# A change to a kernel

A Trainium2 kernel in raw Bass. Each change is traced through the code before it is run; then its result is given, and at the end why.

## The inputs

The reference program's inputs, by name, type and shape:

~~~text
x: float32 [12500, 16]
src: int32 [412500]
dst: int32 [412500]
edge_attr_16: float32 [412500, 16]
edge_attr_8: float32 [412500, 8]
node_vec1: float32 [12500, 1]
L0_gnn_W1: float32 [16, 256]
L0_gnn_b1: float32 [256]
L0_gnn_W2: float32 [256, 256]
L0_gnn_b2: float32 [256]
L0_gnn_root: float32 [16, 16]
L0_gnn_bias: float32 [16]
L0_gnn_gamma: float32 [16]
L0_gnn_beta: float32 [16]
L1_gnn_W_msg_tp: float32 [16, 8, 16]
L1_gnn_W_msg_lin: float32 [16, 16]
L1_gnn_W_upd_tp: float32 [16, 16, 16]
L1_gnn_W_upd_lin: float32 [16, 16]
~~~

## The kernel

This version passes the check below. Parts that the changes do not touch are left out, as marked.

~~~python
import math
from contextlib import ExitStack, contextmanager
import numpy as np
import concourse.bass as bass
from concourse import mybir
P = 128
D = 16
T = 8
GE = P * T
W = 2
WIDE = 4
ACT_TILES = 3
RING = 4
AHEAD = 3
TP = T - WIDE
TABLES = TP + 1
HR = P // D
HI = 2 * HR
# ... lines 19 to 25 left out
def need(engine, sem, count):
    if isinstance(count, int) and count <= 0:
        return
    engine.wait_ge(sem, count)
def each(engine, count, body, head=2, tail=0):
# ... lines 31 to 38 left out
def each_ring(engine, count, body, ring=4):
# ... lines 40 to 67 left out
class Shapes:
    def __init__(self, n, e):
        self.N, self.E = n, e
        self.FULL = e // GE
        self.G = 2 * math.ceil((self.FULL + 1) / 2)
# ... lines 73 to 80 left out
        self.LC = 2 * math.ceil(math.ceil(n / HI) / 4)
        self.LO = math.ceil(n / HI)
        assert self.LC <= 512 and HI * self.LO <= n + P
def build(nc, x, src, dst, ea16, ea8, W1, b1, W2, b2, root, bias, gamma, beta,
          Wmsg, Wmsg_lin, Wupd, Wupd_lin, out):
    S = Shapes(x.shape[0], src.shape[0])
    with ExitStack() as ctx:
        def sb(name, shape, dt, c=ctx):
            return c.enter_context(nc.sbuf_tensor(name, shape, dt))
# ... lines 90 to 106 left out
        k.iota = sb("iota", [P, W * P], bf16)
# ... lines 108 to 144 left out
def setup(nc, S, k, sem, src, dst, x, W1, b1, W2, b2, root, bias, gamma, beta):
    G, chunks = S.G, S.chunks
    CH = len(chunks)
    with ExitStack() as c:
        def sb(name, shape, dt):
            return c.enter_context(nc.sbuf_tensor(name, shape, dt))
# ... lines 151 to 168 left out
        ps_s = [ps(f"ps_s{i}") for i in range(2)]
# ... lines 170 to 209 left out
        def _(pool):
# ... lines 211 to 222 left out
            pool.iota(iota_i[:, :], pattern=[[1, W * P]], base=0, channel_multiplier=0).then_inc(cst, 1)
            pool.iota(pidx_i[:, :], pattern=[[0, 1]], base=0, channel_multiplier=1).then_inc(cst, 1)
            pool.iota(k.weight[:, :].bitcast(i32), pattern=[[0, 1]], base=(187 << 23),
# ... lines 226 to 243 left out
        def _(v):
            link = chain(v, dve)
            v.wait_ge(cst, 6)
            v.tensor_copy(k.iota[:, :], iota_i[:, :])
# ... lines 248 to 266 left out
            def spread_in(i):
                n = chunks[i][1]
                need(v, spread, i - 1)
                v.tensor_tensor(diag[i % 2][0:n, :, 0:n],
                                k.ident[0:n, 0:n].unsqueeze(1).broadcast_to([n, 4, n]),
                                vals[0:n, i, :].unsqueeze(2).broadcast_to([n, 4, n]), ALU.mult
                                ).then_inc(diag_ready, 1)
            def spread_out(i):
                g0, n = chunks[i]
                v.wait_ge(spread, i + 1)
                y = ps_s[i % 2]
# ... lines 278 to 285 left out
            def body(ch, s, use):
# ... lines 287 to 289 left out
                v.tensor_tensor(k.agg[:, bass.ds(ch * T, T), :], y[:, :, D:2 * D],
                                k.bias[:, :].unsqueeze(1).broadcast_to([P, T, D]), ALU.add
# ... lines 292 to 324 left out
        def _(a):
# ... lines 326 to 343 left out
            for i, (g0, n) in enumerate(chunks):
                a.wait_ge(tr_s, i + 1)
                for h in range(2):
                    last = a.activation(k.src[:, g0:g0 + n, 4 * h:4 * h + 4],
                                        ps_s[h][:, :, 0:n].rearrange("p t g -> p g t"), ACT.Copy)
                last.then_inc(ev_s, 1)
        @block.tensor
        def _(pe):
# ... lines 352 to 355 left out
            for i, (g0, n) in enumerate(chunks):
                pe.wait_ge(s_flt, i + 1)
                need(pe, ev_s, i)
                for t in range(T):
                    last = pe.transpose(ps_s[t // 4][:, t % 4, 0:n], flt[1][i][:, t::T], k.ident[0:n, 0:n])
# ... lines 361 to 369 left out
            for i, (g0, n) in enumerate(chunks):
                pe.wait_ge(diag_ready, i + 1)
                need(pe, vals_out, i - 1)
                pe.matmul(ps_s[i % 2][:, :, 0:n], k.ones[0:n, :], diag[i % 2][0:n, :, 0:n],
# ... lines 374 to 376 left out
        def sb(name, shape, dt):
            return c.enter_context(nc.sbuf_tensor(name, shape, dt))
        self.S, self.k = S, k
# ... lines 380 to 388 left out
        S, k = self.S, self.k
# ... lines 390 to 419 left out
def clear_tables(engine, S, k, zeroed):
    n = S.N * D // 125
    per = [(s, min(512, n - s)) for s in range(0, n, 512)]
    for t in range(TP):
# ... lines 424 to 427 left out
    engine.wait_ge(zeroed, 16 * TP * (len(per) + 1))
class Norm:
    def __init__(self, nc, S, sem, c, name):
        def sb(n, shape):
            return c.enter_context(nc.sbuf_tensor(f"{name}_{n}", shape, f32))
# ... lines 433 to 436 left out
    def vector(self, v, link, x, h):
        def over(t):
            return t[:, :].unsqueeze(2).broadcast_to(self.shape)
# ... lines 440 to 455 left out
        self.S, self.k_src, self.weights, self.width = S, src, weights, width
# ... lines 457 to 503 left out
def layer0(nc, S, k, sem, c, ea16, n_passes):
    G = S.G
    def sb(name, shape, dt):
        return c.enter_context(nc.sbuf_tensor(name, shape, dt))
# ... lines 508 to 534 left out
    with nc.Fori(0, n_passes) as _:
        with nc.Block() as block:
# ... lines 537 to 562 left out
            def _(a):
# ... lines 564 to 567 left out
                def edges_hi(g, s, use):
                    a.wait_ge(ea_in[s], 16 * (use + 1))
                    need(a, q["e_turned"], g)
                    a.activation(ea_parts[:, :, 0:3, :],
                                 ea[s][:, :, :].unsqueeze(2).broadcast_to([P, T, 3, D]),
                                 ACT.Copy).then_inc(q["e_hi"], 1)
                def edges_mid(g):
                    a.wait_ge(q["e_res"], g + 1)
                    a.activation(ea_parts[:, :, 3:5, :],
                                 ea_res[:, :, :].unsqueeze(2).broadcast_to([P, T, 2, D]),
# ... lines 578 to 683 left out
            def _(v):
                link = chain(v, q["l0_dve"])
                set_windows(v, link, k, S.B, W)
                link(v.scalar_tensor_tensor(k.rel[:, :, :],
                                            k.win[:, :].unsqueeze(2).broadcast_to([P, G, T]), float(-P),
# ... lines 689 to 700 left out
                def unit(g, r, u, lap):
# ... lines 702 to 706 left out
                    v.tensor_tensor(prod[u % 2][:, :, :, :], ps_w[u][:, :, :, :],
                                    xg[r][:, 2 * u:2 * u + 2, 0:D].unsqueeze(2).broadcast_to([P, 2, D, D]),
# ... lines 709 to 728 left out
                def one_hot(g, s, tiles):
                    if tiles[0] == 0:
                        need(v, q["scattered"], g - 1)
                    for t in tiles:
                        last = v.tensor_scalar(hot[s][:, t, :], k.iota[:, :],
# ... lines 734 to 778 left out
def between(nc, S, k, sem, c, Wmsg, Wmsg_lin, Wupd_lin):
    def sb(name, shape, dt=f32):
        return c.enter_context(nc.sbuf_tensor(name, shape, dt))
# ... lines 782 to 816 left out
    def _(v):
        link = chain(v, n["bt_dve"])
        valid = k.valid[:, :].unsqueeze(2).broadcast_to([P, S.BP, D])
        def over(t):
            return t[:, :].unsqueeze(1).broadcast_to([P, S.BP, D])
# ... lines 822 to 839 left out
        norm.vector(v, link, k.x, k.h)
        v.sem_inc(n["h1_ready"], 1)
        link(v.tensor_tensor(k.x[:, :, :], k.x[:, :, :], k.h[:, :, :], ALU.add))
        def body(c_, s, use):
            for j in range(2):
                piece, b0 = c_ * 2 + j, c_ * T + 4 * j
                v.wait_ge(n["q_hi"], piece + 1)
                need(v, n["q_lo"], piece - 1)
                y = lin.bank(s, j)[:, :].rearrange("p (b w) -> p b w", w=P)
                v.tensor_tensor(res[j][:, :, :], y, k.Q[:, bass.ds(b0, 4), 0, :],
                                ALU.subtract).then_inc(lin.taken, 1)
            for j in range(2):
                piece, b0 = c_ * 2 + j, c_ * T + 4 * j
                v.wait_ge(n["q_mid"], piece + 1)
                v.tensor_tensor(k.Q[:, bass.ds(b0, 4), 2, :], res[j][:, :, :],
                                k.Q[:, bass.ds(b0, 4), 1, :], ALU.subtract).then_inc(n["q_lo"], 1)
        each(v, S.NC, body, head=2 + S.NC % 2)
    @block.scalar
    def _(a):
        a.wait_ge(n["bd_in"], 16 * T)
        a.activation(bd_msg[:, :, :].rearrange("p b (h j) -> p b h j", j=J),
                     bd_jh[:, :, :].rearrange("p b (j h) -> p b h j", j=J),
                     ACT.Copy).then_inc(n["bd_turned"], 1)
        a.wait_ge(n["bn_var"], 1)
        a.activation(mean[:, :], var[:, :], ACT.Sqrt).then_inc(n["bn_sd"], 1)
        norm.scalar(a)
        def parts(c_, s, use):
            if not isinstance(c_, int) or c_ + 1 < S.NC:
                lin.copy(a, c_ + 1, 1 - s)
            for j in range(2):
                piece, b0 = c_ * 2 + j, c_ * T + 4 * j
                a.wait_ge(lin.done, piece + 1)
                y = lin.bank(s, j)[:, :].rearrange("p (b w) -> p b w", w=P)
                a.activation(k.Q[:, bass.ds(b0, 4), 0, :], y, ACT.Copy).then_inc(n["q_hi"], 1)
            for j in range(2):
                piece, b0 = c_ * 2 + j, c_ * T + 4 * j
                a.wait_ge(lin.taken, piece + 1)
                a.activation(k.Q[:, bass.ds(b0, 4), 1, :], res[j][:, :, :], ACT.Copy).then_inc(n["q_mid"], 1)
        lin.copy(a, 0, 0)
        each(a, S.NC, parts, head=3 - S.NC % 2, tail=1)
    @block.tensor
    def _(pe):
        for r in range(2):
            pe.wait_ge(n["bn_part"], r + 1)
            pe.matmul(ps_m[:, r, :], k.ones[:, :], sums[:, :], start=True, stop=True).then_inc(n["bn_sum"], 1)
        pe.wait_ge(n["bd_turned"], 1)
        pe.wait_ge(n["h1_ready"], 1)
        lin.tensor(pe, k.ident[:, :])
def layer1(nc, S, k, sem, c, ea8, n_passes):
    G, J = S.G, ea8.shape[1]
    NORM = float(1.0 / np.float32(np.sqrt(D * J)))
    def sb(name, shape, dt):
        return c.enter_context(nc.sbuf_tensor(name, shape, dt))
    def ps(name, shape, dt=f32):
        return c.enter_context(nc.psum_tensor(name, shape, dt))
    ea = [sb(f"e8_{s}", [P, T, J], f32) for s in range(2)]
    dst_row = [sb(f"dst_row{s}", [P, GE], i16) for s in range(2)]
    src_row = [sb(f"src_row{s}", [P, TP, P], i16) for s in range(2)]
    hotT = [sb(f"hotT{s}", [P, GE], bf16) for s in range(2)]
    same = [sb(f"same{s}", [P, TP, P], bf16) for s in range(2)]
    q_win = [sb(f"q_win{s}", [P, 3 * P], bf16) for s in range(2)]
    node_id = sb("node_id", [P, G], f32)
    prod = [sb(f"prod1_{s}", [P, 4, D, J], f32) for s in range(2)]
    pre = [sb(f"pre{s}", [P, T, D], f32) for s in range(2)]
    msg = [sb(f"msg1_{s}", [P, T, D], f32) for s in range(2)]
    msg_res = sb("msg1_res", [P, TP, D], f32)
    NP = 3 * D + 1
    parts = [sb(f"parts1_{s}", [P, TP, 3 * (D + 1)], bf16) for s in range(2)]
    halves = [sb(f"halves{s}", [P, WIDE, D, 2], f32r) for s in range(2)]
    def part_of(s, a):
        return parts[s][:, :, :].rearrange("p t (f a) -> p t f a", a=3)[:, :, 0:D, a]
    total = [sb(f"total{s}", [P, TP, D], f32) for s in range(2)]
    gap = sb("gap", [P, G, TP], f32)
    row_f = [sb(f"row_f{s}", [P, TP], f32) for s in range(2)]
    row = [sb(f"row{s}", [P, TP], i32) for s in range(2)]
    ps_q = [ps(f"ps_q1{u}", [P, 4, D, J]) for u in range(2)]
    ps_s = [ps(f"ps_s1{s}", [P, T, 64]) for s in range(2)]
    iota_col = sb("iota_col", [P, 2 * S.LC], i16)
    src_i = sb("src_int", [P, G, WIDE], i32)
    src_col = sb("src_col", [P, G, WIDE], f32)
# ... lines 920 to 926 stand in the diff
    ps_wide = ps("ps_wide", [P, 4, 512])
    names = ("l1_dve l1_tables hotT_ready same_ready gathered mult1 red1 silu_ready n_hi n_res n_mid n_lo "
             "summed total_ready rowf_ready row_ready scatters_begun "
             "half_hi half_lo mask_ready col_ready squared col_ready_act place_ready wide_done acc_added").split()
    q = {n: sem(n) for n in names}
    in_sems = {n: [sem(f"{n}{s}") for s in range(2)] for n in ("e8_in", "drow_in", "srow_in", "win_in")}
    added = [sem(f"sum_added{t}") for t in range(TP)]
    weights_set, tables_dve, iota_set = sem("weights_set"), sem("tables_dve"), sem("iota_set")
    with ExitStack() as c_:
        first_windows(nc, k, sem, c_, "l1", k.first_node)
    with nc.Block() as block:
        @block.gpsimd
        def _(pool):
            pool.iota(iota_col[:, :], pattern=[[1, 2 * S.LC]], base=0, channel_multiplier=0).then_inc(iota_set, 1)
            pool.wait_ge(iota_set, 1)
        @block.vector
        def _(v):
            link = chain(v, tables_dve)
            v.memset(acc[:, :, :], 0.0)
            v.tensor_scalar(gap[:, :, :], k.src[:, :, 0:TP], k.trash[:, 0:1], None, ALU.subtract)
            link(v.tensor_copy(src_i[:, :, :], k.src[:, :, TP:]))
            link(v.tensor_scalar(src_i[:, :, :], src_i[:, :, :], int(math.log2(HI)), None,
                                 ALU.arith_shift_right))
            link(v.tensor_copy(src_col[:, :, :], src_i[:, :, :]))
            v.tensor_scalar_mul(minus_col[:, :, :], src_col[:, :, :], -1.0)
            link(v.scalar_tensor_tensor(src_r[:, :, :], src_col[:, :, :], float(-HI), k.src[:, :, TP:],
                                        ALU.mult, ALU.add))
            for s in range(2):
                v.tensor_copy(parts[s][:, :, 3 * D:NP], k.weight[:, :].unsqueeze(1).broadcast_to([P, TP, 1])
                              ).then_inc(weights_set, 1)
            v.wait_ge(weights_set, 2)
    with nc.Fori(0, n_passes) as _:
        with nc.Block() as block:
            @block.sync
            def _(sp):
                sp.wait_ge(q["l1_tables"], 1)
                def load(g, s, use):
                    e0 = min(g * GE, S.E - GE) if isinstance(g, int) else g * GE
                    need(sp, q["mult1"], (g - 1) * 2)
                    need(sp, q["hotT_ready"], g - 1)
                    need(sp, q["same_ready"], g - 1)
                    need(sp, q["gathered"], (g - 1) * 2)
                    at = sp.value_load(k.win_i[0:1, bass.ds(g, 1)], min_val=0, max_val=P * (S.BP - 1))
                    sp.dma_start(q_win[s][:, :], k.q_rows[bass.ds(at, P), :]
                                 ).then_inc(in_sems["win_in"][s], 16)
                    sp.dma_start(ea[s][:, :, :].rearrange("p t f -> p (t f)"),
                                 ea8[bass.ds(e0, GE), :].rearrange("(p t) f -> p (t f)", t=T)
                                 ).then_inc(in_sems["e8_in"][s], 16)
                    sp.dma_start(dst_row[s][:, :],
                                 k.dst_rows[bass.ds(g, 1), :].broadcast_to([P, GE])
                                 ).then_inc(in_sems["drow_in"][s], 16)
                    sp.dma_start(src_row[s][:, 0:TP, :].rearrange("p t f -> p (t f)"),
                                 k.src_rows[bass.ds(g, 1), 0:TP * P].broadcast_to([P, TP * P])
                                 ).then_inc(in_sems["srow_in"][s], 16)
                each(sp, G, load, tail=2)
            @block.vector
            def _(v):
                link = chain(v, q["l1_dve"])
                set_windows(v, link, k, P * (S.BP - 1), P)
                link(v.tensor_scalar(node_id[:, :], k.win[:, :], k.pidx[:, 0:1], None, ALU.add))
                v.sem_inc(q["l1_tables"], 1)
                def one_hot(g, s, use):
                    v.wait_ge(in_sems["drow_in"][s], 16 * (use + 1))
                    need(v, q["gathered"], (g - 1) * 2)
                    v.tensor_scalar(hotT[s][:, :], dst_row[s][:, :], node_id[:, bass.ds(g, 1)], None,
                                    ALU.is_equal).then_inc(q["hotT_ready"], 1)
                def same_source(g, s, use):
                    v.wait_ge(in_sems["srow_in"][s], 16 * (use + 1))
                    need(v, q["summed"], g - 1)
                    for t in range(TP):
                        last = v.tensor_scalar(same[s][:, t, :], src_row[s][:, t, :],
                                               k.src[:, bass.ds(g, 1), t:t + 1].rearrange("p g t -> p (g t)"),
                                               None, ALU.is_equal)
                    last.then_inc(q["same_ready"], 1)
                def unit(g, s, u, use):
                    n = g * 2 + u
                    if u == 0:
                        v.wait_ge(in_sems["e8_in"][s], 16 * (use + 1))
                    v.wait_ge(q["gathered"], n + 1)
                    need(v, q["red1"], n - 1)
                    v.tensor_tensor(prod[u][:, :, :, :], ps_q[u][:, :, :, :],
                                    ea[s][:, 4 * u:4 * u + 4, :].unsqueeze(2).broadcast_to([P, 4, D, J]),
                                    ALU.mult).then_inc(q["mult1"], 1)
                def sum_unit(g, s, u):
                    n = g * 2 + u
                    v.wait_ge(q["mult1"], n + 1)
                    if u == 0:
                        need(v, q["silu_ready"], g - 1)
                    v.tensor_reduce(pre[s][:, 4 * u:4 * u + 4, :],
                                    prod[u][:, :, :, :], X,
                                    ALU.add).then_inc(q["red1"], 1)
                def residue(g, s):
                    v.wait_ge(q["n_hi"], g + 1)
                    need(v, q["n_lo"], g)
                    v.tensor_tensor(msg_res[:, :, :], msg[s][:, 0:TP, :], part_of(s, 0),
                                    ALU.subtract).then_inc(q["n_res"], 1)
                def half_low(g, s):
                    v.wait_ge(q["half_hi"], g + 1)
                    need(v, q["place_ready"], g - 1)
                    v.tensor_tensor(halves[s][:, :, :, 1], msg[s][:, TP:, :],
                                    halves[s][:, :, :, 0].bitcast(f32), ALU.subtract).then_inc(q["half_lo"], 1)
                def low(g, s):
                    v.wait_ge(q["n_mid"], g + 1)
                    v.tensor_tensor(part_of(s, 2), msg_res[:, :, :], part_of(s, 1),
                                    ALU.subtract).then_inc(q["n_lo"], 1)
                def columns(g, s):
                    need(v, q["wide_done"], g - 1)
                    for w in range(WIDE - ACT_TILES):
                        last = v.tensor_scalar(
                            hot_col[s][:, w, :, :].rearrange("p a b -> p (a b)"),
                            iota_col[:, :], src_col[:, bass.ds(g, 1), w], None, ALU.is_equal)
                    last.then_inc(q["col_ready"], 1)
# ... lines 1039 to 1052 stand in the diff
                    v.wait_ge(q["summed"], g + 1)
                    need(v, q["row_ready"], g - 1)
                    v.scalar_tensor_tensor(row_f[s][:, 0:TP], ps_s[s][:, 0:TP, D], k.weight25[:, 0:1],
                                           gap[:, bass.ds(g, 1), 0:TP].rearrange("p g t -> p (g t)"),
                                           ALU.is_lt, ALU.mult).then_inc(q["rowf_ready"], 1)
                one_hot(0, 0, 0)
                same_source(0, 0, 0)
                def body(g, s, use):
                    ahead = not isinstance(g, int)
                    unit(g, s, 0, use)
                    if ahead or g >= 1:
                        residue(g - 1, 1 - s)
                    sum_unit(g, s, 0)
                    if ahead or g + 1 < G:
                        one_hot(g + 1, 1 - s, use if s == 0 else use + 1)
                    unit(g, s, 1, use)
                    if ahead or g >= 1:
                        low(g - 1, 1 - s)
                        half_low(g - 1, 1 - s)
                    sum_unit(g, s, 1)
                    if ahead or g >= 2:
                        rows_to(g - 2, s)
                    if ahead or g >= 1:
                        place(g - 1, 1 - s)
                    if ahead or g >= 1:
                        columns(g - 1, 1 - s)
                    if ahead or g + 1 < G:
                        same_source(g + 1, 1 - s, use if s == 0 else use + 1)
                each(v, G, body, head=4, tail=2)
# ... lines 1082 to 1090 stand in the diff
                                ALU.add).then_inc(q["acc_added"], 1)
                v.wait_ge(q["acc_added"], 1)
            @block.scalar
            def _(a):
                def silu(g, s):
                    a.wait_ge(q["red1"], g * 2 + 2)
                    need(a, q["n_res"], g - 1)
                    need(a, q["half_lo"], g - 1)
                    a.activation(msg[s][:, :, :], pre[s][:, :, :], ACT.Silu,
                                 scale=NORM).then_inc(q["silu_ready"], 1)
                def hi(g, s):
                    a.wait_ge(q["silu_ready"], g + 1)
                    need(a, q["summed"], g - 1)
                    a.activation(part_of(s, 0), msg[s][:, 0:TP, :], ACT.Copy).then_inc(q["n_hi"], 1)
                def half_high(g, s):
                    a.wait_ge(q["silu_ready"], g + 1)
                    need(a, q["place_ready"], g - 1)
                    a.activation(halves[s][:, :, :, 0], msg[s][:, TP:, :], ACT.Copy).then_inc(q["half_hi"], 1)
                def mid(g, s):
                    a.wait_ge(q["n_res"], g + 1)
                    a.activation(part_of(s, 1), msg_res[:, :, :], ACT.Copy).then_inc(q["n_mid"], 1)
                def total_out(g, s):
                    a.wait_ge(q["rowf_ready"], g + 1)
                    for t in range(TP):
                        need(a, added[t], 16 * (g - 1))
                    a.activation(total[s][:, 0:TP, :], ps_s[s][:, 0:TP, 0:D], ACT.Copy
                                 ).then_inc(q["total_ready"], 1)
                def rows_out(g, s):
                    a.activation(row[s][:, 0:TP], row_f[s][:, 0:TP], ACT.Identity, bias=k.trash[:, 0:1]
                                 ).then_inc(q["row_ready"], 1)
                def squares(g):
                    need(a, q["wide_done"], g - 1)
                    need(a, q["col_ready_act"], g)
                    for n in range(ACT_TILES):
                        last = a.activation(square[:, n, :], iota_col[:, :], ACT.Square,
                                            bias=minus_col[:, bass.ds(g, 1), WIDE - ACT_TILES + n])
                    last.then_inc(q["squared"], 1)
                def columns(g, s):
                    a.wait_ge(q["squared"], g + 1)
                    a.activation(hot_col[s][:, WIDE - ACT_TILES:, :, :].rearrange("p w a b -> p (w a b)"),
                                 square[:, :, :].rearrange("p w b -> p (w b)"), ACT.Relu,
                                 bias=k.ones[:, 0:1], scale=-1.0).then_inc(q["col_ready_act"], 1)
                def body(g, s, use):
                    silu(g, s)
                    hi(g, s)
                    half_high(g, s)
                    squares(g)
                    mid(g, s)
                    if not isinstance(g, int) or g >= 2:
                        total_out(g - 2, s)
                        rows_out(g - 2, s)
                    columns(g, s)
                each(a, G, body, head=4)
                total_out(G - 2, 0)
                rows_out(G - 2, 0)
                total_out(G - 1, 1)
                rows_out(G - 1, 1)
            @block.tensor
            def _(pe):
                pe.wait_ge(q["l1_tables"], 1)
                def gather(g, s, use):
                    pe.wait_ge(q["hotT_ready"], g + 1)
                    pe.wait_ge(in_sems["win_in"][s], 16 * (use + 1))
                    for u in range(2):
                        need(pe, q["mult1"], g * 2 + u - 1)
                        for w in range(4):
                            t = 4 * u + w
                            for part in range(3):
                                last = pe.matmul(ps_q[u][:, w, :, :].rearrange("p h j -> p (h j)"),
                                                 hotT[s][:, t * P:(t + 1) * P],
                                                 q_win[s][:, part * P:(part + 1) * P],
                                                 start=(part == 0), stop=(part == 2))
                        last.then_inc(q["gathered"], 1)
                def sum_rows(g, s):
                    pe.wait_ge(q["n_lo"], g + 1)
                    pe.wait_ge(q["same_ready"], g + 1)
                    need(pe, q["total_ready"], g - 1)
                    for t in range(TP):
                        for part in range(3):
                            n = D + 1 if part == 0 else D
                            last = pe.matmul(ps_s[s][:, t, 0:n], same[s][:, t, :],
# ... lines 1172 to 1174 left out
                def sum_wide(g, s):
# ... lines 1176 to 1178 left out
                    for w in range(WIDE):
                        for part in range(2):
                            for r in range(2):
                                for a in range(2):
                                    last = pe.matmul(
# ... lines 1184 to 1187 left out
                                        stop=isinstance(g, int) and g == G - 1 and w == WIDE - 1 and part == 1,
# ... lines 1189 to 1201 left out
            def _(pool):
                def scatter(g, s, use):
                    pool.wait_ge(q["row_ready"], g + 1)
                    pool.wait_ge(q["total_ready"], g + 1)
                    for t in range(TP):
# ... lines 1207 to 1212 left out
                for t in range(TP):
# ... lines 1214 to 1216 left out
    with ExitStack() as c_:
# ... lines 1218 to 1236 left out
        def _(sp):
            table = k.sums[TP][0:HI * S.LO, :].rearrange("(c r) f -> c (r f)", r=HI)
# ... lines 1239 to 1245 left out
def finish(nc, S, k, sem, c, Wupd, out):
# ... lines 1247 to 1250 left out
    def sb(name, shape, dt=f32, c=c):
        return c.enter_context(nc.sbuf_tensor(name, shape, dt))
# ... lines 1253 to 1310 left out
    with ExitStack() as c_:
# ... lines 1312 to 1322 left out
        def _(v):
            def body(ch, s, use):
                for j in range(4):
# ... lines 1326 to 1329 left out
                    v.tensor_tensor(prod[j % 2][:, :, :, :],
                                    upd.bank(s, j)[:, :].rearrange("p (b h k) -> p b h k", b=2, h=D),
                                    k.agg[:, bass.ds(b0, 2), :].unsqueeze(3).broadcast_to([P, 2, D, D]),
# ... lines 1333 to 1385 left out
~~~

## The check

Each version is built for the chip and then run in the instruction-level simulator with its race detector on. The run must end, and the outputs must be finite and agree with the reference within bounds. A version can fail by a data race, a semaphore race, a deadlock, NaN or inf, wrong values, a read of memory that it has not written, or a refusal by the build. The simulator fills memory that was never written with NaN and refuses most reads of bytes that still belong to an earlier tile. The race detector takes semaphore waits and drains, with what follows from them, as order. Queue order serves between TensorE's matmuls and transposes, except in the row-tile case below; on another engine it does not order a compute instruction's write after an earlier compute instruction's read, whatever the distance. It also counts as data races, when nothing orders them, two engines on one PSUM bank and 32-partition quadrant, reads included; two matmuls from different row tiles of one tiling mode into one bank and quadrant; and two Pool instructions in which different Q7 cores both read or both write the same 16 partitions, the cores being counted from each operand's start partition. A wait on an engine's compute instruction covers its earlier compute instructions. Most reads of SBUF or PSUM bytes last written under another tensor's name are refused, padding included.

## Change 1, to the kernel above

~~~diff
--- before.py
+++ after.py
@@ -920,7 +920,6 @@
     minus_col = sb("minus_col", [P, G, WIDE], f32)
     square = sb("square", [P, ACT_TILES, 2 * S.LC], bf16)
     src_r = sb("src_r", [P, G, WIDE], f32)
-    mask_r = sb("mask_r", [P, WIDE, HI], f32)
     hot_col = [sb(f"hot_col{s}", [P, WIDE, 2, S.LC], f32r) for s in range(2)]
     placed = [sb(f"placed{s}", [P, WIDE, HI, D, 2], f32r) for s in range(2)]
     acc = sb("acc_wide", [P, 4, S.LC], f32)
@@ -1039,14 +1038,15 @@
                 def place(g, s):
                     need(v, q["wide_done"], g - 1)
                     v.wait_ge(q["half_lo"], g + 1)
-                    v.tensor_tensor(mask_r[:, :, :], k.iota[:, 0:HI].unsqueeze(1).broadcast_to([P, WIDE, HI]),
+                    mask_r = ps_s[1 - s][:, TP:TP + WIDE, 0:HI]
+                    v.tensor_tensor(mask_r, k.iota[:, 0:HI].unsqueeze(1).broadcast_to([P, WIDE, HI]),
                                     src_r[:, bass.ds(g, 1), :].rearrange("p g w -> p (g w)")
                                     .unsqueeze(2).broadcast_to([P, WIDE, HI]), ALU.is_equal
                                     ).then_inc(q["mask_ready"], 1)
                     v.wait_ge(q["mask_ready"], g + 1)
                     v.tensor_tensor(
                         placed[s][:, :, :, :, :].rearrange("p w r f a -> p w r (f a)"),
-                        mask_r[:, :, :].unsqueeze(3).broadcast_to([P, WIDE, HI, 2 * D]),
+                        mask_r.unsqueeze(3).broadcast_to([P, WIDE, HI, 2 * D]),
                         halves[s][:, :, :, :].bitcast(f32).rearrange("p w f a -> p w (f a)").unsqueeze(2)
                         .broadcast_to([P, WIDE, HI, 2 * D]), ALU.mult).then_inc(q["place_ready"], 1)
                 def rows_to(g, s):
@@ -1082,9 +1082,9 @@
                 residue(G - 1, 1)
                 low(G - 1, 1)
                 half_low(G - 1, 1)
+                rows_to(G - 2, 0)
                 place(G - 1, 1)
                 columns(G - 1, 1)
-                rows_to(G - 2, 0)
                 rows_to(G - 1, 1)
                 v.wait_ge(q["wide_done"], G)
                 v.tensor_tensor(acc[:, :, :], acc[:, :, :], ps_wide[:, :, 0:S.LC],
~~~

### Trace

1. The hunks.
- Hunk 1 removes the SBUF tensor `mask_r`, [P, 4, 16] f32.
- Hunk 2 makes `mask_r` the view `ps_s[1 - s][:, 4:8, 0:16]` in PSUM; VectorE writes it and reads it back in `place`. Semaphores are unchanged.
- Hunk 3 moves `rows_to(G - 2, 0)` ahead of `place(G - 1, 1)` in the vector tail.

2. Shapes and bytes. TP = 8 − 4 = 4, HR = 128/16 = 8, HI = 16. `ps_s[s]` is [P, 8, 64] f32, 2048 bytes a partition, the size of one bank. The mask covers rows t = 4..7, columns 0..15. `sum_rows` writes `ps_s[s][:, t, 0:n]` for t = 0..3 and n ≤ 17. The bytes are disjoint and in bounds, but the bank and all four quadrants are shared. The Trainium skill, "PSUM — Partial Sum Buffer", states that two engines on one bank and quadrant collide even at different addresses, reads included. Every access to that bank by another engine therefore needs an order.

3. Are the operands legal? The first `tensor_tensor` writes f32 into PSUM from two SBUF inputs; the same page allows VectorE 4-byte writes. The second takes one PSUM input, `mask_r`, and one SBUF input, `halves[s]`, within the limit of one PSUM tensor input. `v.wait_ge(q["mask_ready"], g + 1)` orders the read after the write under the name `ps_s1*`, so no unwritten byte is read. Later `start` matmuls clear bits, not data, and no matmul targets rows 4..7.

4. Which bank? Group g has slot g % 2. `body(g, s)` calls `place(g - 1, 1 - s)`, so the mask sits in `ps_s[s]`. In general `place(h)` uses the bank of groups h − 1 and h + 1. Its other users are `sum_rows(h ± 1)` on TensorE, `rows_to` on VectorE and `total_out(h ± 1)` on ScalarE.

5. `place(h)` against `sum_rows(h - 1)`. In `body(h + 1)`, `rows_to(h - 1, s)` comes first with `v.wait_ge(q["summed"], g + 1)`, that is `summed` ≥ h. For h = 1 the wait is `summed` ≥ 1, group 0; for h = 0 no earlier group exists. In the tail `place(G - 1, 1)` uses `ps_s[0]`, last summed for G − 2, and hunk 3 puts the wait `summed` ≥ G − 1 ahead of it. The increment of `summed` is in lines left out; the printed waits close this pair.

6. `place(h)` against `sum_rows(h + 1)`. That call waits `n_lo` ≥ h + 2, raised by `low(h + 1)` in `body(h + 2)`, which VectorE issues after `place(h)`. A wait on an engine's compute instruction covers its earlier compute instructions, so the matmuls follow both mask accesses.

7. `place(h)` against `total_out(h + 1)`. It waits `rowf_ready` ≥ h + 2, from `rows_to(h + 1)` in `body(h + 3)`, later on VectorE. Ordered.

8. `place(h)` against `total_out(h - 1)`. Take h = 1, in vector `body(2, 0)`. `rows_to(0, 0)` raises `rowf_ready` to 1, and `place(1, 1)` follows at once, writing `ps_s[0]`. On ScalarE, `body(2, 0)` calls `total_out(0, 0)`, which waits `a.wait_ge(q["rowf_ready"], g + 1)` = 1 and reads `ps_s[0][:, 0:TP, 0:D]`. Both are released at about the same point.

Do the waits of `place(1)` cover that read?
- `half_lo` ≥ 2 comes from VectorE's `half_low(1)`, behind `half_hi` ≥ 2, which is ScalarE's `body(1)`, earlier than `total_out(0)`.
- `rows_to(0)` needs `row_ready` ≥ −1, skipped; in general `row_ready` ≥ h − 2 reaches `rows_out(h - 3)` only.
- `wide_done` ≥ 0 is skipped for h = 1, so TensorE passes on nothing here.

Does `total_out(0)` wait for `place(1)`? Before it ScalarE waits `red1` ≥ 6 (`sum_unit(2, 0, 1)`, ahead of `place(1)`), `place_ready` ≥ 1 (`place(0)` only), `n_res` ≥ 3 and `wide_done` ≥ 1.

9. The `n_res` wait needs a closer look. `mid(2, 0)` stands before `total_out(0, 0)` and does `a.wait_ge(q["n_res"], g + 1)` = 3. The third increment is `residue(2)`, issued in vector `body(3)`, after `place(1)` in `body(2)`. The wait covers VectorE's earlier instructions, so both mask accesses finish before ScalarE reads. This corrects the suspicion of step 8: `place(h)` precedes `total_out(h - 1)` through `mid(h + 1)`, waiting `n_res` ≥ h + 2. At h = 5: `mid(6)` waits for 7, `residue(6)` in `body(7)`, after `place(5)` in `body(6)`. At h = G − 2: `mid(G - 1)` waits for the tail's `residue(G - 1, 1)`, after `body(G - 1)`. Closed for h ≤ G − 2.

10. The last trip, h = G − 1. No `mid(G)` exists. After the loop ScalarE runs `total_out(G - 2, 0)`, reading `ps_s[0]` once `rowf_ready` ≥ G − 1 and `added` allow. Its latest earlier VectorE wait is `n_res` ≥ G, ahead of `place(G - 1, 1)`. With hunk 3, `rows_to(G - 2, 0)` raises `rowf_ready` before `place(G - 1, 1)` writes `ps_s[0]`. That `place` waits `half_lo` ≥ G and `wide_done` ≥ G − 2; `rows_to` needs `row_ready` ≥ G − 3. All these sources lie no later than ScalarE's `body(G - 1)`, before `total_out(G - 2)`. The `added` wait reaches scatter G − 4 only. Neither access is ordered.

11. Weighing. The build rules and the loop trips close. The tail leaves a VectorE write and read and a ScalarE read on `ps_s[0]` with no semaphore path between them. The forecast is a PSUM bank conflict reported as a data race.

Verdict before the run: it fails with a data race (chance of passing: 5 in 100).

### Result

The version failed with a data race.

~~~text
PsumBankConflict: PSUM bank conflict (core 0): Activation READ(ps_s10) and the earlier DVE WRITE(ps_s10) both use PSUM bank 2, partitions 0-31, and nothing orders them: the earlier instruction is DVE instruction #15944 and engine Activation is only synchronized with DVE instructions through #15943.
Prior Instruction I-4459 : DVE TensorTensor wait:S[half_lo]>=404 out=[dt.float32@ps_s10_set+256:[[512, 128], [64, 4], [1, 16]]] in=[dt.bfloat16@iota_set:[[256, 128], [0, 4], [1, 16]], dt.float32@src_r_set+1612:[[1616, 128], [1, 4], [0, 16]]] op=AluOpType.is_equal  update:S[mask_ready]++1
Current Instruction I-4673 : ACT Activation wait:S[sum_added3]>=6416 out=[dt.float32@total0_set:[[64, 128], [1, 64]]] in=[dt.float32@ps_s10_set:[[512, 128], [64, 4], [1, 16]], 0, 1, 0] func=ActivationFunctionType.Copy  update:S[total_ready]++1
~~~

## Trying a fix

Step 10 found this. With G = 404, I-4459 (`half_lo` >= 404) is the mask write of `place(G - 1, 1)`, and I-4673 (`sum_added3` >= 6416 = 16 × 401) is `total_out(G - 2, 0)`. VectorE needs a `total_ready` wait before that write.

~~~diff
--- before.py
+++ after.py
@@ -1084,4 +1084,5 @@
                 half_low(G - 1, 1)
                 rows_to(G - 2, 0)
+                v.wait_ge(q["total_ready"], G - 1)
                 place(G - 1, 1)
                 columns(G - 1, 1)
~~~

The wait for G − 1 counts `total_out(G - 2, 0)`, so both mask accesses follow its read. No cycle is visible: that read needs `rows_to(G - 2, 0)`, now issued earlier, and scatters through G − 4. The remaining `total_ready` increment follows `rows_to(G - 1, 1)`, hence this wait, so it does not race. Inside the loop `mid` orders the pair. The main remaining risk is a bank user or semaphore order in left-out lines. Chance of passing: 92 in 100.

The patched version passed the check.

The run bears out that the tail pair lacked an order. It does not prove the guesses about left-out lines, and the patched version was not run on a chip. The patch cures the fault: `total_out(G - 2, 0)` now finishes before the mask write. It gives up the freedom of `place(G - 1, 1)` to start before that read ends. A ScalarE wait for `place_ready` ≥ G ahead of that read would order the pair too, so the VectorE wait is not the only mend; that variant was not run.

## Why change 1 failed

The deciding rule comes from the Trainium skill, "PSUM — Partial Sum Buffer": two engines may not use one bank and quadrant unordered, even on disjoint bytes. On a chip an overlap raises a collision error and can corrupt the read; the page reports that a write colliding only with a read landed intact. Before the change the mask lay in SBUF, so `place` touched no bank that ScalarE reads.

The trace in hindsight. Step 10 decided it, resting on step 9: the order that `mid` gives in the loop ends with the loop.

Step 8's "Both are released at about the same point" is false: `total_out(0, 0)` stands behind `mid(2, 0)`, which waits `n_res` ≥ 3, raised in vector `body(3)` after `place(1, 1)`. Step 9 corrected this.

Step 5 rested on the left-out increment of `summed`; step 10 rested on left-out lines for `wide_done` and `added`. The message settles that the lines for `wide_done` and `added` add no order to the tail pair, and that the build accepted the operands of step 3; it does not speak of `summed`. The patched version keeps the bank and the wait of step 5 and passed, so the check found no conflict there either.

To carry over. When a scratch tile moves into spare bytes of a PSUM bank that other engines use, list every access by another engine to that bank in the quadrants that the tile covers, and find what orders each one against the tile's own accesses. Check the calls after the loop separately, since a wait that orders the pair in the loop body may have no counterpart there.
